# A change to a kernel

A Trainium2 kernel in raw Bass. Each change is traced through the code before it is run; then its result is given, and at the end why.

## The inputs

From the reference program:

~~~python
kernel_name = 'mk_vit_tower_cls_d1_tok_img512_r4_ab0b83'
~~~

The reference program's inputs, by name, type and shape:

~~~text
x: float32 [64, 3, 224, 224]
cls_tok: float32 [1, 1, 128]
L0_tok_conv_w: float32 [768, 128]
L0_tok_conv_b: float32 [128]
L0_tok_cls_token: float32 [1, 1, 128]
L0_tok_pos_embed: float32 [1, 197, 128]
L0_tok_ln1_w: float32 [4, 128]
L0_tok_ln1_b: float32 [4, 128]
L0_tok_qkv_w: float32 [4, 128, 384]
L0_tok_qkv_b: float32 [4, 384]
L0_tok_proj_w: float32 [4, 128, 128]
L0_tok_proj_b: float32 [4, 128]
L0_tok_ln2_w: float32 [4, 128]
L0_tok_ln2_b: float32 [4, 128]
L0_tok_fc1_w: float32 [4, 128, 256]
L0_tok_fc1_b: float32 [4, 256]
L0_tok_fc2_w: float32 [4, 256, 128]
L0_tok_fc2_b: float32 [4, 128]
L0_tok_norm_w: float32 [128]
L0_tok_norm_b: float32 [128]
L0_attn_Wq: float32 [128, 128]
L0_attn_Wk: float32 [128, 128]
L0_attn_Wv: float32 [128, 128]
L0_attn_Wo: float32 [128, 128]
L0_attn_pW1: float32 [64, 1]
L0_attn_pb1: float32 [64]
L0_attn_pW2: float32 [1, 64]
L0_attn_pb2: float32 [1]
L0_ffn_Wq: float32 [128, 1024]
L0_ffn_bq: float32 [1024]
L0_ffn_keys: float32 [8, 2, 64, 64]
L0_ffn_w_down: float32 [4096, 128]
L0_ffn_w_up: float32 [4096, 128]
~~~

## The kernel

This version passes the check below. Parts that the changes do not touch are left out, as marked.

~~~python
from contextlib import ExitStack
import concourse.bass as bass
from concourse import mybir
ALU = mybir.AluOpType
ACT = mybir.ActivationFunctionType
AX = mybir.AxisListType
F32 = mybir.dt.float32
DIM = 128
HEADS = 8
HD = DIM // HEADS
HID = 256
PATCHES = 196
TOK = PATCHES + 1
C = 99
W = 2 * C
KC = 3 * 16 * 16 // 128
G = 4
# ... lines 18 to 25 left out
class Count:
    made = []
    def __init__(self, sem, per):
        self.sem, self.per = sem, per
        Count.made.append(self)
    def after(self, it, k):
        return it * self.per + (k + 1)
def start(nc):
    with nc.Block() as block:
        @block.gpsimd
        def _(pool):
            for count in Count.made:
                pool.sem_inc(count.sem, 1)
    Count.made.clear()
def build_tower(nc, ctx, B, DEPTH, x_in, base_in, convw_in, layer_in, h, ident):
    NG = B // G
    sb = lambda name, shape: ctx.enter_context(nc.sbuf_tensor(name, shape, F32))
    sem = lambda name: ctx.enter_context(nc.semaphore(name))
    XB = 3
    with ExitStack() as c2:
        xbuf = c2.enter_context(nc.sbuf_tensor("xbuf", [128, XB, KC, W], F32))
        convw = c2.enter_context(nc.sbuf_tensor("convw", [128, KC, DIM], F32))
        base = c2.enter_context(nc.sbuf_tensor("base", [C, 2, 2, DIM], F32))
        emb = [c2.enter_context(nc.psum_tensor(f"emb{i}", [C, 2, DIM], F32)) for i in range(2)]
        x_loaded = [sem(f"x_loaded{i}") for i in range(XB)]
        consts_loaded, x_pad, emb_done, emb_taken, base_done = (
            sem(n) for n in ("consts_loaded", "x_pad", "emb_done", "emb_taken", "base_done"))
        block = c2.enter_context(nc.Block())
        @block.sync
        def _(sp):
            sp.wait_ge(x_pad, 1)
            sp.dma_start(convw[:], convw_in).then_inc(consts_loaded, 16)
            sp.dma_start(base[:], base_in).then_inc(consts_loaded, 16)
            for i in range(B):
                if i >= XB:
                    sp.wait_ge(emb_done, i - XB + 1)
                sp.dma_start(xbuf[:, i % XB, :, 0:PATCHES], x_in[i]).then_inc(x_loaded[i % XB], 16)
        @block.tensor
        def _(pe):
            pe.wait_ge(consts_loaded, 32)
            for i in range(B):
                pe.wait_ge(x_loaded[i % XB], 16 * (i // XB + 1))
                if i >= 2:
                    pe.wait_ge(emb_taken, i - 1)
                for c in range(2):
                    for k in range(KC):
                        mm = nc.tensor.matmul(emb[i % 2][:, c, :], xbuf[:, i % XB, k, c * C:c * C + C],
                                              convw[:, k, :], start=(k == 0), stop=(k == KC - 1))
                mm.then_inc(emb_done, 1)
        @block.vector
        def _(dve):
            nc.vector.memset(xbuf[:, :, :, PATCHES:W], 0.0).then_inc(x_pad, 1)
            dve.wait_ge(consts_loaded, 32)
            nc.vector.tensor_tensor(base[:, 0], base[:, 0], base[:, 1], ALU.add).then_inc(base_done, 1)
            dve.wait_ge(base_done, 1)
            for i in range(B):
                dve.wait_ge(emb_done, i + 1)
                nc.vector.tensor_tensor(h[:, i], emb[i % 2][:], base[:, 0], ALU.add).then_inc(emb_taken, 1)
    BF16 = mybir.dt.bfloat16
    NPAIR = 2
    with ExitStack() as c2:
        sb = lambda name, shape, dt=F32: c2.enter_context(nc.sbuf_tensor(name, shape, dt))
        wts = sb("wts", [128, NW])
        identb = sb("identb", [128, 128], BF16)
        stats = sb("stats", [C, 2, G, 2, 6])
        mv = sb("mv", [C, 2, G, 2, 2])
        rstd = sb("rstd", [C, 2, G, 2])
        neghalf = sb("neghalf", [C, G, 2])
        z = sb("z", [C, 2, G, 2, DIM])
        yT = sb("yT", [128, 2, G, W])
        parts = sb("parts", [128, 2, PARTS, G, W], BF16)
        rest = sb("rest", [128, 2, 2, W])
        qs = sb("qs", [STACK + PARTS, 2, HEADS, G, W], BF16)
        ks = sb("ks", [STACK + PARTS, 2, HEADS, G, W], BF16)
        vaug = sb("vaug", [C, 2, G, 2, HEADS, 32])
        negmax = sb("negmax", [C, G, 2, HEADS])
        mrest = sb("mrest", [C, 2, 2, HEADS])
        mparts = sb("mparts", [C, G, 2, PARTS, HEADS], BF16)
        mrows = sb("mrows", [PARTS * HEADS, G, W], BF16)
        probs = sb("probs", [C, 4, 2, 2, W])
        oraw = sb("oraw", [128, 2, 2, W])
        rsum = sb("rsum", [C, 2, 2, 4])
        o = sb("o", [C, G, 2, DIM])
        oT = sb("oT", [128, G, W])
        gT = sb("gT", [128, G // 2, 2, 2, W])
        PAIR = [c2.enter_context(nc.psum_tensor(f"PAIR{i}", [C, 2, 512], F32)) for i in range(NPAIR)]
        FR = [c2.enter_context(nc.psum_tensor(f"FR{i}", [128, 512], F32)) for i in range(2)]
        WK = [c2.enter_context(nc.psum_tensor(f"WK{i}", [128, 512], F32)) for i in range(2)]
        EARLY = 2
        FRONT_AT = (1, 2, 3)
        plan = []
# ... lines 117 to 142 stand in the diff
        assert len(uses) % 2 == 0
        place = {u: (n % 2, n // 2) for n, u in enumerate(uses)}
        fuses = [("ln1", a) for a in range(G // 2)] + [(name, a) for a in range(G // 2) for name in ("q", "k", "v")]
        fuses += [("max", j) for j in range(G)]
        fplace = {u: (n % 2, n // 2) for n, u in enumerate(fuses)}
        work_ready = [Count(sem(f"work_ready{b}"), len(uses) // 2) for b in range(2)]
        work_taken = [Count(sem(f"work_taken{b}"), len(uses) // 2) for b in range(2)]
        front_ready = [Count(sem(f"front_ready{b}"), len(fuses) // 2) for b in range(2)]
        front_taken = [Count(sem(f"front_taken{b}"), len(fuses) // 2) for b in range(2)]
        wts_loaded = sem("wts_loaded")
        filled = sem("filled")
        spare = sem("spare")
        stats_done = [Count(sem(f"stats_done{n}"), 2 * G) for n in range(2)]
        mv_done = [Count(sem(f"mv_done{n}"), 1) for n in range(2)]
        veps_done = [Count(sem(f"veps_done{n}"), 1) for n in range(2)]
        rstd_done = [Count(sem(f"rstd_done{n}"), 1) for n in range(2)]
        z_done = [Count(sem(f"z_done{n}"), G) for n in range(2)]
        bias_added = [Count(sem(f"bias_added{n}"), 1) for n in range(2)]
        high_done = Count(sem("high_done"), G)
        rest_done = Count(sem("rest_done"), G)
        mid_done = Count(sem("mid_done"), G)
        low_done = Count(sem("low_done"), G)
        stacked = [Count(sem(f"stacked{a}"), 16 * 2 * len(QPARTS)) for a in range(G // 2)]
        pair_ready = [Count(sem(f"pair_ready{b}"), 4 * G) for b in range(NPAIR)]
        pair_taken = [Count(sem(f"pair_taken{b}"), 4 * G) for b in range(NPAIR)]
        msplit = Count(sem("msplit"), G * 5)
        max_stacked = [Count(sem(f"max_stacked{j}"), 16) for j in range(G)]
        av_half = Count(sem("av_half"), G)
        rsum_done = Count(sem("rsum_done"), G)
        start(nc)
        block = c2.enter_context(nc.Block())
        def steps(eng, front, rest_of_front=None):
            with eng.Fori(0, DEPTH) as layer:
                eng.wait_ge(wts_loaded, layer * 16 + 16)
                eng.sem_inc(spare, 1)
                front(layer * (NG + 1), 0, 0)
                with eng.Fori(0, NG // 2) as pair:
                    for par in range(2):
                        g = pair * 2 + par
                        yield layer * NG + g, layer * (NG + 1) + g, g * G, (g + 1) % NG * G, par
                if rest_of_front:
                    rest_of_front(layer * (NG + 1) + NG, 0)
        def upto(eng, count, it, k):
            eng.wait_ge(count.sem, count.after(it, k))
        def ready(eng, it, *use):
            b, n = place[use]
            upto(eng, work_ready[b], it, n + 1)
            return WK[b]
        def taken(eng, it, *use):
            b, n = place[use]
            upto(eng, work_taken[b], it, n + 1)
        def free(eng, it, *use):
            b, n = place[use]
            upto(eng, work_taken[b], it, n)
            return WK[b]
        def fready(eng, f, *use):
            b, n = fplace[use]
            upto(eng, front_ready[b], f, n + 1)
            return FR[b]
        def ftaken(eng, f, *use):
            b, n = fplace[use]
            upto(eng, front_taken[b], f, n + 1)
        def ffree(eng, f, *use):
            b, n = fplace[use]
            upto(eng, front_taken[b], f, n)
            return FR[b]
        def is_fready(*use):
            return front_ready[fplace[use][0]].sem
        def is_ftaken(*use):
            return front_taken[fplace[use][0]].sem
        def is_ready(*use):
            return work_ready[place[use][0]].sem
        def is_taken(*use):
            return work_taken[place[use][0]].sem
        def seat_ready(eng, it, what, j, p):
            upto(eng, pair_ready[SEAT[what]], it, 4 * j + p + 1)
            return PAIR[SEAT[what]]
        def seat_taken(eng, it, what, j, p):
            upto(eng, pair_taken[SEAT[what]], it, 4 * j + p + 1)
        def seat_free(eng, it, what, j, p):
# ... lines 223 to 226 left out
        def _(sp):
# ... lines 228 to 240 left out
            with sp.Fori(0, DEPTH) as layer:
# ... lines 242 to 245 left out
                for j in range(EARLY):
                    stack_max(layer * (NG + 1), 0, j)
                with sp.Fori(0, NG // 2) as pair:
                    for par in range(2):
                        it = layer * NG + pair * 2 + par
                        f = layer * (NG + 1) + pair * 2 + par
                        for j in range(EARLY, G):
                            stack_max(f, par, j)
                        stack(it, f + 1, 1 - par)
                        for j in range(EARLY):
                            stack_max(f + 1, 1 - par, j)
                for j in range(EARLY, G):
# ... lines 258 to 263 left out
        def _(pe):
# ... lines 265 to 278 left out
            def front(f, piece):
                if piece == 0:
                    for a in range(G // 2):
                        turn_norm(ffree(pe, f, "ln1", a), f, 0, a, is_fready("ln1", a))
                    return
                a = piece - 1
                assert fplace["q", a][0] == fplace["ln1", a][0]
                for name, col in (("q", QW), ("k", KW)):
                    nc.tensor.matmul(ffree(pe, f, name, a)[:, 0:2 * W], wts[:, col:col + 128], yT[:, 0, 2 * a:2 * a + 2, :],
                                     start=True, stop=True).then_inc(is_fready(name, a), 1)
                rows(ffree(pe, f, "v", a), a, yT[:, 0], VW, is_fready("v", a))
            def scores(f, par, j, p):
                if p == 0 and j % 2 == 0:
                    upto(pe, stacked[j // 2], f, stacked[j // 2].per)
                ps = seat_free(pe, f, "S", j, p)
# ... lines 294 to 297 left out
                mm.then_inc(pair_ready[SEAT["S"]].sem, 1)
# ... lines 299 to 337 left out
            def layer_front(f, img, par):
                for piece in range(3):
                    front(f, piece)
                maxima(f, par, range(EARLY))
            def maxima(f, par, images):
                for j in images:
                    for p in range(4):
                        scores(f, par, j, p)
                    turn_max(f, j)
            for it, f, img, next_img, par in steps(pe, layer_front, lambda f, par: maxima(f, par, range(EARLY, G))):
                for step in plan:
                    what, a = step[0], step[1]
                    if what == "front":
                        front(f + 1, a)
                    elif what == "S":
                        scores(f, par, a, step[2])
                    elif what == "next S":
# ... lines 355 to 360 left out
                        turn(it, a)
                    elif what == "max":
                        turn_max(f, a)
                    elif what == "next max":
                        turn_max(f + 1, a)
                    elif what == "oT":
                        ps = free(pe, it, "oT", a)
                        for j in (2 * a, 2 * a + 1):
                            taken(pe, it, "turn", j)
                            for c in range(2):
                                mm = nc.tensor.transpose(ps[:, (j % 2) * W + c * C:(j % 2) * W + c * C + C], o[:, j, c, :], ident[0:C, 0:C])
                        mm.then_inc(is_ready("oT", a), 1)
                    elif what == "proj":
                        taken(pe, it, "oT", a)
                        rows(free(pe, it, "proj", a), a, oT, PW, is_ready("proj", a))
                    elif what == "ln2":
                        turn_norm(free(pe, it, "ln2", a), it, 1, a, is_ready("ln2", a))
                    elif what == "f1":
                        hh = step[2]
                        ps = free(pe, it, "f1", a, hh)
                        taken(pe, it, "ln2", a)
                        nc.tensor.matmul(ps[:, 0:2 * W], wts[:, F1W + 128 * hh:F1W + 128 * hh + 128],
                                         yT[:, 1, 2 * a:2 * a + 2, :], start=True, stop=True).then_inc(is_ready("f1", a, hh), 1)
                    elif what == "f2":
                        ps = free(pe, it, "f2", a)
                        taken(pe, it, "f1", a, 0)
                        taken(pe, it, "f1", a, 1)
                        for jj in range(2):
                            for c in range(2):
                                n = jj * 2 + c
                                for hh in range(2):
                                    mm = nc.tensor.matmul(ps[0:C, n * 128:n * 128 + 128], gT[:, a, hh, jj, c * C:c * C + C],
                                                          wts[:, F2W + 128 * hh:F2W + 128 * hh + 128],
                                                          start=(hh == 0), stop=(hh == 1))
                        mm.then_inc(is_ready("f2", a), 1)
        @block.scalar
        def _(act):
            A = nc.scalar
            def front(f, piece):
                if piece == 0:
                    for a in range(G // 2):
                        ps = fready(act, f, "ln1", a)
                        A.activation(flat(yT[:, 0, 2 * a:2 * a + 2, :]), ps[:, 0:2 * W], ACT.Identity,
                                     scale=wts[:, LN1W:LN1W + 1], bias=wts[:, LN1B:LN1B + 1]).then_inc(is_ftaken("ln1", a), 1)
                    return
                a = piece - 1
                for s in stacked:
                    upto(act, s, f, 0)
                for t, (name, b) in enumerate((("q", QB), ("k", KB))):
                    ps = fready(act, f, name, a)
                    A.activation(flat(parts[:, t, 0, 2 * a:2 * a + 2, :]), ps[:, 0:2 * W], ACT.Identity,
                                 bias=wts[:, b:b + 1]).then_inc(high_done.sem, 1)
            def copy_max(f, j):
                ps = fready(act, f, "max", j)
                upto(act, max_stacked[j], f, 0)
                A.copy(mrows[:, j].rearrange("p (q w) -> p q w", q=2),
                       ps[:].bitcast(BF16)[0:PARTS * HEADS, 0:200].rearrange("p (q w) -> p q w", q=2)[:, :, 0:C]
                       ).then_inc(is_ftaken("max", j), 1)
            def layer_front(f, img, par):
                for piece in range(3):
                    front(f, piece)
                for j in range(EARLY):
                    copy_max(f, j)
            def rest_of_front(f, par):
                for j in range(EARLY, G):
                    copy_max(f, j)
            for it, f, img, next_img, par in steps(act, layer_front, rest_of_front):
                for i in range(G + 1):
                    for p in range(4):
                        if i < G:
                            ps = seat_ready(act, it, "ST", i, p)
                            if i >= 1 and p == 0:
                                upto(act, av_half, it, i)
                            if i >= 1 and p == 2:
                                ready(act, it, "av", i - 1, 0)
                            A.activation(probs[:, p].rearrange("p h k w -> p h (k w)"), ps[:, :, 0:2 * W], ACT.Exp,
                                         scale=float(HD) ** -0.5).then_inc(pair_taken[SEAT["ST"]].sem, 1)
                        if p == 0 and i >= 1:
                            ps = ready(act, it, "av", i - 1, 0)
                            if i >= 3:
# ... lines 441 to 448 stand in the diff
                    ps = ready(act, it, "oT", a)
                    A.copy(flat(oT[:, 2 * a:2 * a + 2, :]), ps[:, 0:2 * W]).then_inc(is_taken("oT", a), 1)
                for a in range(G // 2):
                    ps = ready(act, it, "ln2", a)
                    A.activation(flat(yT[:, 1, 2 * a:2 * a + 2, :]), ps[:, 0:2 * W], ACT.Identity,
                                 scale=wts[:, LN2W:LN2W + 1], bias=wts[:, LN2B:LN2B + 1]).then_inc(is_taken("ln2", a), 1)
                    for hh in range(2):
                        ps = ready(act, it, "f1", a, hh)
                        A.activation(flat(gT[:, a, hh]), ps[:, 0:2 * W], ACT.Gelu,
                                     bias=wts[:, F1B + hh:F1B + hh + 1]).then_inc(is_taken("f1", a, hh), 1)
                for j in range(EARLY):
                    copy_max(f + 1, j)
        @block.vector
        def _(dve):
            V = nc.vector
            V.memset(ks[STACK:STACK + PARTS], 1.0).then_inc(filled, 1)
            V.memset(vaug[:, :, :, :, :, 0:HD + 1], 1.0).then_inc(filled, 1)
            V.memset(vaug[:, :, :, :, :, HD + 1:32], 0.0).then_inc(filled, 1)
            V.tensor_copy(identb[:], ident[:]).then_inc(filled, 1)
            def statistics(it, img, n):
                for j in range(G):
                    for c in range(2):
                        V.bn_stats(stats[:, n, j, c, :], h[:, img + j, c, :]).then_inc(stats_done[n].sem, 1)
                upto(dve, stats_done[n], it, 2 * G)
                dve.sem_inc(spare, 1)
                for j in range(G):
                    for c in range(2):
                        agg = V.bn_aggr(mv[:, n, j, c, :], stats[:, n, j, c, :])
                agg.then_inc(mv_done[n].sem, 1)
            def normalise(it, img, n):
                upto(dve, rstd_done[n], it, 1)
                for j in range(G):
                    for c in range(2):
                        zz = V.tensor_scalar(z[:, n, j, c, :], h[:, img + j, c, :], mv[:, n, j, c, 0:1],
                                             rstd[:, n, j, c:c + 1], ALU.subtract, ALU.mult)
                    zz.then_inc(z_done[n].sem, 1)
            def front(f, par, a):
                pair = slice(2 * a, 2 * a + 2)
                for t, (name, b) in enumerate((("q", QB), ("k", KB))):
                    n = 2 * a + t
                    upto(dve, high_done, f, n + 1)
                    ps = FR[fplace[(name, a)][0]]
                    part = lambda i: flat(parts[:, t, i, pair, :])
                    rs = flat(rest[:, t])
                    V.scalar_tensor_tensor(rs, ps[:, 0:2 * W], wts[:, b:b + 1], part(0), ALU.add, ALU.subtract
                                           ).then_inc(is_ftaken(name, a), 1)
                    ftaken(dve, f, name, a)
                    V.tensor_copy(part(1), rs).then_inc(mid_done.sem, 1)
                    upto(dve, mid_done, f, n + 1)
                    V.tensor_tensor(part(2), rs, part(1), ALU.subtract).then_inc(low_done.sem, 1)
                    upto(dve, low_done, f, n + 1)
                ps = fready(dve, f, "v", a)
                for jj in range(2):
                    vv = V.tensor_tensor(
                        vaug[:, par, 2 * a + jj, :, :, 0:HD],
                        ps[0:C, jj * 256:jj * 256 + 256].rearrange("p (n h e) -> p n h e", n=2, h=HEADS),
                        wts[0:C, VB:VB + 128].rearrange("p (n h e) -> p n h e", n=1, h=HEADS).to_broadcast([C, 2, HEADS, HD]),
                        ALU.add)
                vv.then_inc(is_ftaken("v", a), 1)
            def layer_front(f, img, par):
                statistics(f, img, 0)
                normalise(f, img, 0)
                for a in range(G // 2):
# ... lines 512 to 519 stand in the diff
                                    axis=AX.X, op=ALU.max, negate=True).then_inc(pair_taken[SEAT["S"]].sem, 1)
            def rest_of_front(f, par):
                for j in range(EARLY, G):
                    maxima(f, j)
            def add_to_h(it, img, name, n, a):
                if a == 0:
                    upto(dve, bias_added[n], it, 1)
                ps = ready(dve, it, name, a)
                hp = h[:, bass.ds(img + 2 * a, 2), :, :].rearrange("p i c d -> p (i c d)")
# ... lines 529 to 537 stand in the diff
                        taken(dve, it, "turn", i - 1)
                    ps = ready(dve, it, "turn", i)
                    pv = ps[0:C, :].rearrange("p (n e) -> p n e", e=32)
                    V.reciprocal(rsum[:].rearrange("p q h g -> p (q h g)"), pv[:, :, HD]).then_inc(rsum_done.sem, 1)
                    upto(dve, rsum_done, it, i + 1)
                    V.tensor_tensor(o[:, i].rearrange("p q (h e) -> p (q h) e", e=HD), pv[:, :, 0:HD],
                                    rsum[:].rearrange("p q h (g o) -> p (q h g) o", o=1).to_broadcast([C, 2 * HEADS, HD]),
                                    ALU.mult).then_inc(is_taken("turn", i), 1)
                    for a in range(G // 2):
# ... lines 547 to 557 stand in the diff
                    add_to_h(it, img, "f2", 1, a)
                taken(dve, it, "f2", G // 2 - 1)
                dve.sem_inc(spare, 1)
        @block.gpsimd
        def _(pool):
            P = nc.gpsimd
            P.memset(neghalf[:], -0.5).then_inc(filled, 1)
            P.memset(rstd[:], 0.0).then_inc(filled, 1)
            pool.wait_ge(filled, 6)
            def deviations(it, n):
                upto(pool, mv_done[n], it, 1)
                pool.sem_inc(spare, 1)
                P.tensor_scalar(rstd[:, n], mv[:, n, :, :, 1], EPS, None, ALU.add).then_inc(veps_done[n].sem, 1)
                upto(pool, veps_done[n], it, 1)
                P.tensor_tensor(rstd[:, n], rstd[:, n], neghalf[:], ALU.pow).then_inc(rstd_done[n].sem, 1)
            def add_bias(img, n, col):
                pool.sem_inc(spare, 1)
                hp = h[:, bass.ds(img, G), :, :].rearrange("p i c d -> p (i c) d")
                P.tensor_tensor(hp, hp, wts[0:C, col:col + 128].rearrange("p (n d) -> p n d", n=1)
                                .to_broadcast([C, 2 * G, DIM]), ALU.add).then_inc(bias_added[n].sem, 1)
            def split_max(f, j):
                seat_taken(pool, f, "S", j, 3)
                pool.sem_inc(spare, 1)
                m = negmax[:, j]
                for n, op in enumerate((lambda: P.tensor_copy(mparts[:, j, :, 0], m),
                                        lambda: P.tensor_tensor(mrest[:, 0], m, mparts[:, j, :, 0], ALU.subtract),
                                        lambda: P.tensor_copy(mparts[:, j, :, 1], mrest[:, 0]),
                                        lambda: P.tensor_tensor(mrest[:, 1], mrest[:, 0], mparts[:, j, :, 1], ALU.subtract),
                                        lambda: P.tensor_copy(mparts[:, j, :, 2], mrest[:, 1]))):
                    op().then_inc(msplit.sem, 1)
                    upto(pool, msplit, f, 5 * j + n + 1)
                    pool.sem_inc(spare, 1)
            def layer_front(f, img, par):
                deviations(f, 0)
                for j in range(EARLY):
                    split_max(f, j)
            def rest_of_front(f, par):
                for j in range(EARLY, G):
                    split_max(f, j)
# ... lines 597 to 604 stand in the diff
                add_bias(img, 1, F2B)
                split_max(f + 1, 1)
def build_norm(nc, B, normw_in, cls_in, h):
    with ExitStack() as ctx:
        sb = lambda name, shape: ctx.enter_context(nc.sbuf_tensor(name, shape, F32))
        sem = lambda name: ctx.enter_context(nc.semaphore(name))
        wb = sb("norm_wb", [C, 2, DIM])
        stats = sb("n_stats", [C, G, 2, 6])
        mv = sb("n_mv", [C, G, 2, 2])
        rstd = sb("n_rstd", [C, G, 2])
        neghalf = sb("n_neghalf", [C, G, 2])
        z = sb("n_z", [C, 2, G, 2, DIM])
        loaded, spare, filled, cls_stored = sem("norm_loaded"), sem("n_spare"), sem("n_filled"), sem("cls_stored")
        stats_done = Count(sem("n_stats_done"), 2 * G)
        mv_done = Count(sem("n_mv_done"), 1)
        veps_done = Count(sem("n_veps_done"), 1)
        rstd_done = Count(sem("n_rstd_done"), 1)
        z_done = Count(sem("n_z_done"), 1)
        scaled = Count(sem("n_scaled"), 1)
        shifted = Count(sem("n_shifted"), 1)
        start(nc)
        block = ctx.enter_context(nc.Block())
        @block.sync
        def _(sp):
            sp.dma_start(wb[:], normw_in).then_inc(loaded, 16)
            sp.wait_ge(shifted.sem, shifted.after(B // G, 0))
            sp.dma_start(h[C - 1:C, :, 1, :], cls_in).then_inc(cls_stored, 16)
            sp.wait_ge(cls_stored, 16)
        @block.vector
        def _(dve):
            dve.wait_ge(loaded, 16)
            with dve.Fori(0, B // G) as it:
                for j in range(G):
                    for c in range(2):
                        nc.vector.bn_stats(stats[:, j, c, :], h[:, it * G + j, c, :]).then_inc(stats_done.sem, 1)
                dve.wait_ge(stats_done.sem, stats_done.after(it, 2 * G))
                dve.sem_inc(spare, 1)
                for j in range(G):
                    for c in range(2):
                        agg = nc.vector.bn_aggr(mv[:, j, c, :], stats[:, j, c, :])
                agg.then_inc(mv_done.sem, 1)
                dve.wait_ge(rstd_done.sem, rstd_done.after(it, 1))
                for j in range(G):
                    for c in range(2):
                        zz = nc.vector.tensor_scalar(z[:, 0, j, c, :], h[:, it * G + j, c, :], mv[:, j, c, 0:1],
                                                     rstd[:, j, c:c + 1], ALU.subtract, ALU.mult)
                zz.then_inc(z_done.sem, 1)
                dve.wait_ge(z_done.sem, z_done.after(it, 1))
                row = lambda n: wb[:, n:n + 1, :].to_broadcast([C, 2 * G, DIM])
                nc.vector.tensor_tensor(z[:, 1].rearrange("p j c d -> p (j c) d"), z[:, 0].rearrange("p j c d -> p (j c) d"),
                                        row(0), ALU.mult).then_inc(scaled.sem, 1)
                dve.wait_ge(scaled.sem, scaled.after(it, 1))
                nc.vector.tensor_tensor(h[:, bass.ds(it * G, G), :, :].rearrange("p j c d -> p (j c) d"),
                                        z[:, 1].rearrange("p j c d -> p (j c) d"), row(1), ALU.add).then_inc(shifted.sem, 1)
        @block.gpsimd
        def _(pool):
            nc.gpsimd.memset(neghalf[:], -0.5).then_inc(filled, 1)
            pool.wait_ge(filled, 1)
            with pool.Fori(0, B // G) as it:
                pool.wait_ge(mv_done.sem, mv_done.after(it, 1))
                pool.sem_inc(spare, 1)
                nc.gpsimd.tensor_scalar(rstd[:], mv[:, :, :, 1], EPS, None, ALU.add).then_inc(veps_done.sem, 1)
                pool.wait_ge(veps_done.sem, veps_done.after(it, 1))
                nc.gpsimd.tensor_tensor(rstd[:], rstd[:], neghalf[:], ALU.pow).then_inc(rstd_done.sem, 1)
AQ, AK, AV, AO = 0, 128, 256, 384
AMASK = 640
ANW = 648
TOPK = W // 10
SEG = 2 * HEADS
def build_attention(nc, B, attw_in, h, ident):
    with ExitStack() as ctx:
        sb = lambda name, shape: ctx.enter_context(nc.sbuf_tensor(name, shape, F32))
        sem = lambda name: ctx.enter_context(nc.semaphore(name))
        wts = sb("a_wts", [128, ANW])
        stats = sb("a_stats", [C, 2, 6])
        mv = sb("a_mv", [C, 2, 2])
        rstd = sb("a_rstd", [C, 2])
        neghalf = sb("a_neghalf", [C, 2])
        z = sb("a_z", [C, 2, DIM])
        zT = sb("a_zT", [128, W])
# ... lines 685 to 694 left out
        oT = sb("a_oT", [128, 2, W])
# ... lines 696 to 733 left out
        def upto(eng, count, n, k):
            eng.wait_ge(count.sem, count.after(n, k))
        @block.sync
        def _(sp):
            sp.dma_start(wts[:], attw_in).then_inc(loaded, 16)
        @block.tensor
        def _(pe):
            def front(n):
                upto(pe, z_done, n, 1)
                upto(pe, k_taken, n, 0)
                for c in range(2):
                    mm = nc.tensor.transpose(z_ps[:, c * C:c * C + C], z[:, c, :], ident[0:C, 0:C])
                mm.then_inc(z_turned.sem, 1)
                upto(pe, zT_done, n, 1)
                upto(pe, v_taken, n, 0)
                nc.tensor.matmul(q_ps, wts[:, AQ:AQ + 128], zT[:], start=True, stop=True).then_inc(q_ready.sem, 1)
                nc.tensor.matmul(k_ps, wts[:, AK:AK + 128], zT[:], start=True, stop=True).then_inc(k_ready.sem, 1)
                upto(pe, q_taken, n, 1)
                upto(pe, k_taken, n, 1)
                for hd in range(HEADS):
                    if hd >= 2:
                        upto(pe, mag_done, n, hd - 1)
                    for c in range(2):
                        mm = nc.tensor.matmul(SC[hd % 2][:, c * W:c * W + W], qm[:, hd, c * C:c * C + C], kT[:],
                                              start=True, stop=True)
                    mm.then_inc(scores_ready.sem, 1)
# ... lines 760 to 780 left out
            def back(n, par):
# ... lines 782 to 791 left out
                for c in range(2):
                    for half in range(2):
                        mm = nc.tensor.matmul(PR[:, c * 128:c * 128 + 128], oT[:, half, c * C:c * C + C],
# ... lines 795 to 798 left out
            for n in range(2):
                front(n)
                values(n)
            with steps(pe) as it:
                for par in range(2):
                    n = it * 2 + par
                    front(n + 2)
# ... lines 806 to 808 left out
        def _(act):
            def front(n, par):
                upto(act, z_turned, n, 1)
                upto(act, v_ready, n, 0)
                nc.scalar.copy(zT[:], z_ps).then_inc(zT_done.sem, 1)
                upto(act, q_ready, n, 1)
                for hd in range(HEADS):
                    cp = nc.scalar.activation(qm[:, hd], q_ps, ACT.Identity, scale=wts[:, AMASK + hd:AMASK + hd + 1])
                cp.then_inc(q_taken.sem, 1)
                upto(act, k_ready, n, 1)
                nc.scalar.copy(kT[:], k_ps).then_inc(k_taken.sem, 1)
# ... lines 820 to 830 left out
            def back(n):
# ... lines 832 to 839 left out
                nc.scalar.copy(oT[:].rearrange("p k w -> p (k w)"), OT[:, 0:2 * W]).then_inc(oT_taken.sem, 1)
            act.wait_ge(loaded, 16)
            act.wait_ge(filled, 2)
            for n in range(2):
                front(n, n)
                magnitudes(n, n)
                values(n, n)
            with steps(act) as it:
                for par in range(2):
                    n = it * 2 + par
                    front(n + 2, par)
# ... lines 851 to 856 left out
        def _(dve):
# ... lines 858 to 933 left out
        def _(pool):
# ... lines 935 to 960 left out
TK = 8
# ... lines 962 to 965 left out
def build_ffn(nc, B, ffnq_in, ffnk_in, ffnb_in, iota_in, wdown_in, wup_in, h, ident):
# ... lines 967 to 970 left out
    for g, (t0, t1) in enumerate(GROUPS):
        for t in range(t0, t1, UNIT):
            units.append((g, t, min(t + UNIT, t1)))
    per_group = [sum(1 for u in units if u[0] == g) for g in range(len(GROUPS))]
    with ExitStack() as ctx:
# ... lines 976 to 993 left out
        pairs = sb("f_pairs", [C, SEG, TK, TK])
# ... lines 995 to 1043 left out
        def upto(eng, count, it, k):
            eng.wait_ge(count.sem, count.after(it, k))
# ... lines 1046 to 1056 left out
        with ExitStack() as c2:
# ... lines 1058 to 1063 left out
            def _(sp):
# ... lines 1065 to 1071 left out
            def _(pe):
# ... lines 1073 to 1084 left out
            def _(dve):
# ... lines 1086 to 1102 left out
        def _(pe):
# ... lines 1104 to 1169 left out
        def _(act):
# ... lines 1171 to 1195 left out
        def _(dve):
# ... lines 1197 to 1234 left out
            def key_numbers(fr):
# ... lines 1236 to 1238 left out
                mark(V.tensor_tensor(pairs[:],
                                     top[:, :, 0, :].rearrange("p s (a o) -> p s a o", o=1).to_broadcast([C, SEG, TK, TK]),
                                     top[:, :, 1:2, :].to_broadcast([C, SEG, TK, TK]), ALU.add))
            def best_pairs(fr):
                met(fr)
                V.tensor_copy(topf[:], topi[:])
                for s in range(SEG):
                    last = V.max(best[:, s, :], pairs[:, s].rearrange("p a b -> p (a b)"))
                mark(last)
            def pair_numbers(fr):
                met(fr)
                V.tensor_tensor(ex[:, 0], best[:], best[:, :, 0:1].to_broadcast([C, SEG, TK]), ALU.subtract).then_inc(diff_done.sem, 1)
                for s in range(SEG):
                    last = V.max_index(besti[:, s, :], best[:, s, :], pairs[:, s].rearrange("p a b -> p (a b)"))
# ... lines 1253 to 1366 left out
        def _(pool):
# ... lines 1368 to 1395 left out
def build(nc, B, DEPTH, x_in, base_in, convw_in, layer_in, ident_in, normw_in, cls_in, attw_in, ffnq_in, ffnk_in, ffnb_in, iota_in, wdown_in, wup_in, out, stage=9):
    with ExitStack() as ctx:
# ... lines 1398 to 1400 left out
        with nc.Block() as block:
            @block.sync
            def _(sp):
# ... lines 1404 to 1412 left out
        with ExitStack() as c2:
# ... lines 1414 to 1416 left out
            def _(sp):
# ... lines 1418 to 1485 left out
~~~

## The check

Each version is built for the chip and then run in the instruction-level simulator with its race detector on. The run must end, and the outputs must be finite and agree with the reference within bounds. A version can fail by a data race, a semaphore race, a deadlock, NaN or inf, wrong values, a read of memory that it has not written, or a refusal by the build. The simulator fills memory that was never written with NaN and refuses most reads of bytes that still belong to an earlier tile. The race detector takes semaphore waits and drains, with what follows from them, as order. Queue order serves between TensorE's matmuls and transposes, except in the row-tile case below; on another engine it does not order a compute instruction's write after an earlier compute instruction's read, whatever the distance. It also counts as data races, when nothing orders them, two engines on one PSUM bank and 32-partition quadrant, reads included; two matmuls from different row tiles of one tiling mode into one bank and quadrant; and two Pool instructions in which different Q7 cores both read or both write the same 16 partitions, the cores being counted from each operand's start partition. A wait on an engine's compute instruction covers its earlier compute instructions. Most reads of SBUF or PSUM bytes last written under another tensor's name are refused, padding included.

## Change 1, to the kernel above

~~~diff
--- before.py
+++ after.py
@@ -117,26 +117,26 @@
         late = [("S", j, p) for j in range(EARLY, G) for p in range(4)]
         for i in range(G + 1):
             for p in range(4):
-                plan += [late.pop(0) for _ in range(2) if late]
+                plan += [late.pop(0)] if late else []
                 if i < G:
                     plan.append(("ST", i, p))
                 if p == 0 and i >= 1:
                     plan.append(("av", i - 1, 1))
-                if p in (1, 3) and i == 1:
-                    plan.append(("max", EARLY + p // 2))
+                if p == 1 and i in (1, 2):
+                    plan.append(("max", EARLY + i - 1))
                 if p == 2 and i < G:
                     plan.append(("av", i, 0))
                 if p == 3 and i >= 1:
                     plan.append(("turn", i - 1))
             if i in FRONT_AT:
                 plan.append(("front", FRONT_AT.index(i)))
+        after = [("next S", j, p) for j in range(EARLY) for p in range(4)]
         for a in range(G // 2):
-            plan += [("oT", a), ("proj", a)]
+            plan += [("oT", a), after.pop(0), ("proj", a)]
+        plan += [after.pop(0), after.pop(0)]
         for a in range(G // 2):
-            plan += [("next S", a, p) for p in range(4)] if a == 0 else []
-            plan += [("ln2", a), ("f1", a, 0), ("f1", a, 1)]
-        plan += [("next S", 1, p) for p in range(4)] + [("next max", 0)]
-        plan += [("f2", a) for a in range(G // 2)] + [("next max", 1)]
+            plan += [("ln2", a), after.pop(0), ("f1", a, 0)] + ([after.pop(0)]) + [("f1", a, 1)]
+        plan += [("next max", 0), ("f2", 0), ("f2", 1), ("next max", 1)]
         assert EARLY == 2 and G == 4
         SEAT = {"S": 0, "ST": 1}
         uses = [u for u in plan if u[0] not in ("S", "ST", "front", "max", "next S", "next max") and not (u[0] == "av" and u[2] == 1)]
@@ -441,8 +441,8 @@
                                 ready(act, it, "turn", i - 3)
                             A.copy(oraw[:, (i - 1) % 2].rearrange("p h w -> p (h w)"), ps[:, 0:2 * W]
                                    ).then_inc(is_taken("av", i - 1, 0), 1)
-                        if p in (1, 3) and i == 1:
-                            copy_max(f, EARLY + p // 2)
+                        if p == 1 and i in (1, 2):
+                            copy_max(f, EARLY + i - 1)
                     if i in FRONT_AT:
                         front(f + 1, FRONT_AT.index(i))
                 for a in range(G // 2):
@@ -512,8 +512,8 @@
                     front(f, par, a)
                 for j in range(EARLY):
                     maxima(f, j)
-            def maxima(f, j):
-                for p in range(4):
+            def maxima(f, j, pairs=range(4)):
+                for p in pairs:
                     ps = seat_ready(dve, f, "S", j, p)
                     V.tensor_reduce(negmax[:, j, :, 2 * p:2 * p + 2].rearrange("p q h -> p h q"),
                                     ps[:, :, 0:2 * W].rearrange("p h (q k) -> p h q k", q=2)[:, :, :, 0:TOK],
@@ -529,9 +529,9 @@
                 V.tensor_tensor(hp, hp, ps[0:C, :], ALU.add).then_inc(is_taken(name, a), 1)
             for it, f, img, next_img, par in steps(dve, layer_front, rest_of_front):
                 dve.sem_inc(spare, 1)
-                for j in range(EARLY, G):
-                    maxima(f, j)
+                maxima(f, 2)
                 statistics(f + 1, next_img, 0)
+                maxima(f, 3)
                 normalise(f + 1, next_img, 0)
                 for i in range(G):
                     if i >= 1:
@@ -547,11 +547,12 @@
                         if i + 1 == FRONT_AT[a + 1]:
                             front(f + 1, 1 - par, a)
                 for a in range(G // 2):
+                    maxima(f + 1, 0, [a])
                     add_to_h(it, img, "proj", 0, a)
                 taken(dve, it, "proj", G // 2 - 1)
                 dve.sem_inc(spare, 1)
                 statistics(it, img, 1)
-                maxima(f + 1, 0)
+                maxima(f + 1, 0, [2, 3])
                 normalise(it, img, 1)
                 maxima(f + 1, 1)
                 for a in range(G // 2):
@@ -597,8 +598,9 @@
             for it, f, img, next_img, par in steps(pool, layer_front, rest_of_front):
                 upto(pool, z_done[0], f, G)
                 add_bias(img, 0, PB)
-                rest_of_front(f, par)
+                split_max(f, 2)
                 deviations(f + 1, 0)
+                split_max(f, 3)
                 deviations(it, 1)
                 split_max(f + 1, 0)
                 upto(pool, z_done[1], it, G)
~~~

### Trace

1. The diff, in its order.
- Plan: late S scores fall from two per (i, p) slot to one. `max` 2 and 3 move from i=1, p=1 and p=3 to p=1 of i=1 and i=2. The eight `next S` steps spread over oT/proj, ln2 and f1, and `next max` 0 moves before f2. Touches PAIR[0], FR banks, WK banks, pair_*/front_*/work_* semaphores.
- ScalarE: `copy_max` moves to p=1 of i=1 and i=2 (FR, mrows, front_taken).
- `maxima` takes a `pairs` argument.
- VectorE: `maxima(f, 2)`, statistics, `maxima(f, 3)`, normalise.
- VectorE tail: `maxima(f + 1, 0, [a])` before each proj add, then `[2, 3]` after statistics.
- Pool: split_max 2, deviations, split_max 3 replace `rest_of_front` before `deviations`.

2. Does the plan still build? `after` holds 2 images x 4 pairs = 8. Pops: two in the oT loop, two after it, then two for each of two `a` in the ln2 loop, 8 in all. `late` holds 8 and is emptied by i=0 and i=1, four each; the conditional guards the empty list. `uses` keeps 4 av, 4 turn, 2 oT, 2 proj, 2 ln2, 4 f1, 2 f2 = 20, which is even, so the assert holds. The order among those uses is the same as before, since only filtered names moved between them.

3. The new PE order, written out.
- i=0: S(2,0), ST(0,0), S(2,1), ST(0,1), S(2,2), ST(0,2), av(0,0), S(2,3), ST(0,3).
- i=1: S(3,0), ST(1,0), av(0,1), S(3,1), ST(1,1), max 2, S(3,2), ST(1,2), av(1,0), S(3,3), ST(1,3), turn 0. Since `FRONT_AT = (1, 2, 3)`, `("front", 0)` then follows.
- i=2: ST(2,0), av(1,1), ST(2,1), max 3, ST(2,2), av(2,0), ST(2,3), turn 1, front 1.
So max 3 of f now stands after front piece 0 of f+1. In the old plan both max 2 and max 3 were inside i=1, before that front.

4. Does that reversal matter for the FR banks? `fuses` is ln1 0, ln1 1, q0, k0, v0, q1, k1, v1, max 0, max 1, max 2, max 3: twelve entries. `fplace` is `(n % 2, n // 2)`:
- bank 0: ln1 0, q0, v0, k1, max 0, max 2.
- bank 1: ln1 1, k0, q1, v1, max 1, max 3.
Each `front_taken[b]` has per = 6, and max 3 is bank 1's index 5, the last use of its round.

5. What does front piece 0 wait for? In PE, `turn_norm(ffree(pe, f, "ln1", a), f, 0, a, ...)`, called as `front(f + 1, a)` with a=0. `ffree` does `upto(eng, front_taken[b], f, n)` with n=0, and `after(it, k)` is `it * per + (k + 1)`. On the first trip f=0, so the argument is 1 and the wait is front_taken >= 1*6 + 0 + 1 = 7 on each bank.

6. Values reached on the first trip. `start` puts 1 into each count.
- Bank 0: ln1 0 is taken by ScalarE, q0, v0 and k1 by VectorE, max 0 by the layer front's `copy_max`, max 2 by `copy_max` at i=1, p=1. That makes 1 + 6 = 7, so ln1 0 can pass.
- Bank 1: ln1 1, k0, q1, v1, max 1 make 1 + 5 = 6. The seventh needs max 3.
PE therefore blocks on front_taken[1] >= 7 with the value at 6, in the a=1 trip of piece 0.

7. Can anything else supply the missing increment? Increments on `is_ftaken` printed for these uses are: ln1 by ScalarE once per a; q and k by `V.scalar_tensor_tensor` once each; v by `vv` once per a; max by `A.copy` in copy_max once per j. Each use gives one. The missing one is `copy_max(f, 3)`, which starts with `fready(act, f, "max", 3)`: front_ready[1] >= 0*6 + 6 + 1 = 7. That needs PE's turn_max(0, 3), which is at i=2, behind the blocked front in PE's own instruction stream. The body of turn_max is left out, but no order of its lines lets it run before the PE instruction that precedes it.

8. Does ScalarE escape? Its `copy_max(f, EARLY + i - 1)` for j=3 is at i=2, p=1, after `front(f + 1, 0)` at the end of i=1. That front waits `fready(act, 1, "ln1", 1)`, front_ready[1] >= 8. Bank 1's ready count stands at 6. ScalarE is thus stuck behind PE too, and the cycle is closed even on PE alone: front(1,0) waits for max 3, max 3 waits for PE to leave front(1,0).

9. Might PE be held earlier? S(2,p) and S(3,p) need PAIR[0] freed by VectorE's `maxima(f, 2)` and `maxima(f, 3)`. Between them is `statistics(f + 1, next_img, 0)`, which waits only its own stats_done. The normalise comes after `maxima(f, 3)`, so all eight scores drain. Pool's split_max(f, 2) waits pair 3 of image 2, then deviations waits mv_done[0] from the statistics, then split_max(f, 3) waits image 3. No cycle here; z of f+1 is produced, and PE reaches the bank wait.

10. Is a race possible sooner in the moved code? The reads of FR for max 2 are behind `fready`. negmax[:, 2] is read by Pool after seat_taken for p=3. VectorE's second bn_aggr into mv[:, 0] comes after `maxima(f, 2)`, whose seat_ready is behind PE's scores, which depend on the front built from z of f, so the earlier normalise reads are ordered. The spread `maxima(f + 1, 0, [a])` steps are never reached on the first group.

11. Weighing. The build's printed asserts hold and the first group runs into i=1. On every schedule PE then needs front_taken[1] = 7 while only 6 increments can precede it, so no later change matters. The forecast is a deadlock in the first group: PE waits in front(1, 0) for a bank whose last user, max 3, is queued behind it.

Verdict before the run: it deadlocks (chance of passing: 3 in 100).

### Result

The version deadlocked.

~~~text
DeadlockException: Deadlock detected!
simulate(): machine quiescent with 7 timeline(s) still parked — deadlock:
  Core 0: PE waits for ACT, ACT waits for PE.
  The program has branches, so an instruction said to be still to come may never run.
  Core 0: PE is stuck at I-1890 (RegisterAlu, just before kernel.py:270): front_taken1 (Sem116) is 6 and must be >= 7. ACT I-2899 (Activation, kernel.py:403) adds 1 on each pass of its loop, and ACT is stuck in that loop at I-3011; 17 more instructions would add to it.
  Core 0: ACT is stuck at I-3011 (Activation, kernel.py:403): front_ready1 (Sem114) is 6 and must be >= 8. PE I-1573 (Matmult, kernel.py:270) adds 1 on each pass of its loop, and PE is stuck in that loop at I-1890; 17 more instructions would add to it.
  Core 0: PL is stuck at I-4379 (EventSemaphore, just before kernel.py:571): mv_done1 (Sem123) is 1 and must be >= 2. DVE I-3801 (BNStatsAggregate, kernel.py:476) would add 1, but comes 70 instructions after I-3628, where DVE is stuck; 1 more instruction would add to it.
  Core 0: DVE is stuck at I-3628 (Reciprocal, kernel.py:541): work_ready0 (Sem109) is 3 and must be >= 4. PE I-1798 (Matmult, kernel.py:319) adds 1 on each pass of its loop, and PE is stuck in that loop at I-1890; 19 more instructions would add to it.
  Core 0: SP is stuck at I-1387 (DMACopy, kernel.py:240): front_taken1 (Sem116) is 6 and must be >= 7. ACT I-2899 (Activation, kernel.py:403) adds 1 on each pass of its loop, and ACT is stuck in that loop at I-3011; 17 more instructions would add to it.
~~~

## Trying a fix

Steps 5 to 8 of the trace found this. Sem116, front_taken1, is 6 and PE needs 7; Sem114, front_ready1, is 6 and ACT needs 8. `("max", 3)` and `copy_max(f, 3)` must precede `front(f + 1, 0)`, so both return to i=1, p=3.

~~~diff
--- before.py
+++ after.py
@@ -123,6 +123,6 @@
                 if p == 0 and i >= 1:
                     plan.append(("av", i - 1, 1))
-                if p == 1 and i in (1, 2):
-                    plan.append(("max", EARLY + i - 1))
+                if p in (1, 3) and i == 1:
+                    plan.append(("max", EARLY + p // 2))
                 if p == 2 and i < G:
                     plan.append(("av", i, 0))
@@ -442,6 +442,6 @@
                             A.copy(oraw[:, (i - 1) % 2].rearrange("p h w -> p (h w)"), ps[:, 0:2 * W]
                                    ).then_inc(is_taken("av", i - 1, 0), 1)
-                        if p == 1 and i in (1, 2):
-                            copy_max(f, EARLY + i - 1)
+                        if p in (1, 3) and i == 1:
+                            copy_max(f, EARLY + p // 2)
                     if i in FRONT_AT:
                         front(f + 1, FRONT_AT.index(i))
~~~

PE issues S(3,3) just before max 3 in the same slot, and VectorE and Pool reach image 3 without needing the next front, so bank 1 gets its seventh increment. ScalarE copies in the same order. The risk is the spread `next S` steps, which the first run never reached: their seat order matches `maxima(f + 1, 0, [a])`, and no count changes, but left-out waits could hide a race. A pass is likely. Chance of passing: 86 in 100.

The patched version passed the check.

The pass confirms the order `max` 3, then `front(f + 1, 0)`, and that the spread scores and tail run clean here, though not on a chip. The patch cures the fault and gives up only the later slot of `max` 3; `max` 2 stays where the change has it. The forecast's "S(3,3) just before max 3" is inexact: ST(1,3) stands between them. The two hunks were not tested apart.

## Why change 1 failed

The deciding rule comes from the code: `ffree` counts takes, so a bank's first use in a round waits for all six takes of the round before, and each engine issues its stream in order. Before the change `max` 3 stood at i=1, p=3, ahead of the front on PE and on ScalarE. A chip would hang too, since the Trainium skill lists an unsatisfiable set of semaphore waits as a cause of hangs; not run there.

The trace in hindsight. Steps 4 to 8 decided it, and the patched version bears them out.

Step 1 is false in "`next max` 0 moves before f2": the old plan already had `[("next max", 0)]` ahead of the two `f2` entries, and the order of those four steps is unchanged. Nothing rested on it.

Step 7 relied on the left-out body of `turn_max`, but rightly argued that its lines cannot matter. The result settles step 9: PE does reach the bank wait, and VectorE gets past both maxima and the normalise to the `turn` 1 reciprocal. Step 10 was right that the spread `maxima(f + 1, 0, [a])` steps are not reached in the failing run; the patched version reached them and passed.

To carry over. When a step that uses a PSUM bank whose turns are kept by counts is moved in an engine's plan, list that bank's uses in their assigned order and check that the producer and the consumer still issue them in that order, the next round's first use included.
